# Run-node table moved from the edge-table stage into the projection stage, with per-copy counting of the transposed-block evacuations

A Trainium2 kernel in raw Bass, reviewed for correctness before it was run.

## The reference

~~~python
import numpy as np
import jax
import jax.numpy as jnp
def _softmax(x, axis=-1):
    return jax.nn.softmax(x, axis=axis)
def _gelu(x):
    return jax.nn.gelu(x, approximate=True)
def _silu(x):
    return jax.nn.silu(x)
def _sigmoid(x):
    return jax.nn.sigmoid(x)
def _layernorm(x, axis=-1, eps=1e-05):
    m = jnp.mean(x, axis=axis, keepdims=True)
    v = jnp.var(x, axis=axis, keepdims=True)
    return (x - m) / jnp.sqrt(v + eps)
def _scatter_add(tgt, idx, src, axis=0):
    return tgt.at[idx].add(src)
def _segment_sum(src, seg, n):
    return jax.ops.segment_sum(src, seg, n)
kernel_name = 'mk_gnn_resnorm_d1_gnn_r8_388573'
def setup_inputs(seed: int=0):
    np.random.seed(seed)
    _w = jnp.asarray
    def _rec_inputs():
        import jax
        import jax.numpy as jnp
        _gk = jax.random.key(seed)
        x = -6.415e-05 + 1 * jax.random.normal(jax.random.fold_in(_gk, 1), (6250, 512), jnp.float32)
        _s = jax.random.randint(jax.random.fold_in(_gk, 2), (50000,), 0, 6250, jnp.int32)
        _d = jax.random.randint(jax.random.fold_in(_gk, 3), (50000,), 0, 6250, jnp.int32)
        _loop = jnp.arange(6250, dtype=jnp.int32)
        src = jnp.concatenate([_s, _d, _loop])
        dst = jnp.concatenate([_d, _s, _loop])
        _o = jnp.argsort(dst, stable=True)
        src = src[_o]
        dst = dst[_o]
        return (x, src, dst)
    x, src, dst = _rec_inputs()
    def _L0_gnn_setup():
        import jax, jax.numpy as jnp
        import numpy as np
        N, E, DM, H, DFF = (2500, 80000, 512, 8, 256)
        DK = DM // H
        def _layernorm(x, g, b, eps=1e-05):
            mu = jnp.mean(x, axis=-1, keepdims=True)
            var = jnp.mean(jnp.square(x - mu), axis=-1, keepdims=True)
            return (x - mu) * jax.lax.rsqrt(var + eps) * g + b
        key = jax.random.key(seed)
        ks = jax.random.split(key, 12)
        s = 0.02
        h = jax.random.normal(ks[0], (N, DM), dtype=jnp.float32)
        src = jax.random.randint(ks[1], (E,), 0, N, dtype=jnp.int32)
        dst = jnp.sort(jax.random.randint(ks[2], (E,), 0, N, dtype=jnp.int32))
        return {'h': h, 'src': src, 'dst': dst, 'Wq': jax.random.normal(ks[3], (DM, DM), dtype=jnp.float32) * s, 'Wk': jax.random.normal(ks[4], (DM, DM), dtype=jnp.float32) * s, 'Wv': jax.random.normal(ks[5], (DM, DM), dtype=jnp.float32) * s, 'Wo': jax.random.normal(ks[6], (DM, DM), dtype=jnp.float32) * s, 'ln1_g': jnp.ones((DM,), jnp.float32), 'ln1_b': jnp.zeros((DM,), jnp.float32), 'ln2_g': jnp.ones((DM,), jnp.float32), 'ln2_b': jnp.zeros((DM,), jnp.float32), 'W1': jax.random.normal(ks[7], (DM, DFF), dtype=jnp.float32) * s, 'b1': jnp.zeros((DFF,), jnp.float32), 'W2': jax.random.normal(ks[8], (DFF, DM), dtype=jnp.float32) * s, 'b2': jnp.zeros((DM,), jnp.float32)}
    _L0_gnn_all = _L0_gnn_setup()
    _L0_gnn_in = {k: v for k, v in _L0_gnn_all.items() if k in ('Wq', 'Wk', 'Wv', 'Wo', 'ln1_g', 'ln1_b', 'ln2_g', 'ln2_b', 'W1', 'b1', 'W2', 'b2')}
    del _L0_gnn_all
    return {'x': x, 'src': src, 'dst': dst, 'L0_gnn_Wq': _L0_gnn_in['Wq'], 'L0_gnn_Wk': _L0_gnn_in['Wk'], 'L0_gnn_Wv': _L0_gnn_in['Wv'], 'L0_gnn_Wo': _L0_gnn_in['Wo'], 'L0_gnn_ln1_g': _L0_gnn_in['ln1_g'], 'L0_gnn_ln1_b': _L0_gnn_in['ln1_b'], 'L0_gnn_ln2_g': _L0_gnn_in['ln2_g'], 'L0_gnn_ln2_b': _L0_gnn_in['ln2_b'], 'L0_gnn_W1': _L0_gnn_in['W1'], 'L0_gnn_b1': _L0_gnn_in['b1'], 'L0_gnn_W2': _L0_gnn_in['W2'], 'L0_gnn_b2': _L0_gnn_in['b2']}
def reference(x, src, dst, L0_gnn_Wq, L0_gnn_Wk, L0_gnn_Wv, L0_gnn_Wo, L0_gnn_ln1_g, L0_gnn_ln1_b, L0_gnn_ln2_g, L0_gnn_ln2_b, L0_gnn_W1, L0_gnn_b1, L0_gnn_W2, L0_gnn_b2):
    import jax
    import jax.numpy as jnp
    def _L0_gnn_ref(h, src, dst, Wq, Wk, Wv, Wo, ln1_g, ln1_b, ln2_g, ln2_b, W1, b1, W2, b2):
        import jax, jax.numpy as jnp
        import numpy as np
        N, E, DM, H, DFF = (2500, 80000, 512, 8, 256)
        DK = DM // H
        def _layernorm(x, g, b, eps=1e-05):
            mu = jnp.mean(x, axis=-1, keepdims=True)
            var = jnp.mean(jnp.square(x - mu), axis=-1, keepdims=True)
            return (x - mu) * jax.lax.rsqrt(var + eps) * g + b
        n = h.shape[0]
        q = (h @ Wq).reshape(n, H, DK)
        k = (h @ Wk).reshape(n, H, DK)
        v = (h @ Wv).reshape(n, H, DK)
        e = jnp.einsum('ehd,ehd->eh', k[src], q[dst]) / np.sqrt(DK).astype(np.float32)
        m = jax.ops.segment_max(e, dst, num_segments=n)
        ex = jnp.exp(e - m[dst])
        z = jax.ops.segment_sum(ex, dst, num_segments=n)
        attn = ex / z[dst]
        a = jax.ops.segment_sum(attn[:, :, None] * v[src], dst, num_segments=n)
        a = a.reshape(n, DM)
        o = a @ Wo
        x = _layernorm(h + o, ln1_g, ln1_b)
        f = jax.nn.relu(x @ W1 + b1) @ W2 + b2
        return _layernorm(x + f, ln2_g, ln2_b)
    x = _layernorm(x + _L0_gnn_ref(x, src, dst, L0_gnn_Wq, L0_gnn_Wk, L0_gnn_Wv, L0_gnn_Wo, L0_gnn_ln1_g, L0_gnn_ln1_b, L0_gnn_ln2_g, L0_gnn_ln2_b, L0_gnn_W1, L0_gnn_b1, L0_gnn_W2, L0_gnn_b2), axis=-1)
    return x
_drawn_inputs = setup_inputs
def setup_inputs(seed=0):
    import zlib
    import numpy as np
    out = dict(_drawn_inputs(seed))
    spreads = {'L0_gnn_ln1_g': (1.0, 0.2),
     'L0_gnn_ln1_b': (0.0, 0.1),
     'L0_gnn_ln2_g': (1.0, 0.2),
     'L0_gnn_ln2_b': (0.0, 0.1),
     'L0_gnn_b1': (0.0, 0.752),
     'L0_gnn_b2': (0.0, 0.1)}
    factors = {'L0_gnn_Wq': 8.0, 'L0_gnn_Wk': 8.0}
    for name, (base, spread) in spreads.items():
        noise = np.random.default_rng([zlib.crc32(name.encode()), seed]).standard_normal(out[name].shape)
        drawn = base * np.exp(spread * noise) if base else spread * noise
        out[name] = jnp.asarray(drawn.astype(out[name].dtype))
    for name, factor in factors.items():
        out[name] = (out[name] * factor).astype(out[name].dtype)
    return out
~~~

## The kernel before

This version passed the check below.

Parts that the change does not touch are left out, as marked.

~~~python
import concourse.bass as bass
from concourse import mybir
from contextlib import ExitStack
N, E, DM, H, DFF = 6250, 106250, 512, 8, 256
DK = DM // H
P = 128
GT = 8
NSLOT = 3
GROUPS = 105
TILES = GROUPS * GT
BLOCKS, BROWS = 7, 120
FULL_ROWS = E // P
TAIL = E % P
LAST_ROWS = FULL_ROWS - (BLOCKS - 1) * BROWS
NT = (N + P - 1) // P
LAST_START = N - P
W = DM + 2 * H
FEW = P // GT
MORE = P - FEW
NULL_A = TILES * FEW
NULL_MORE = TILES * MORE
NULL_B = TILES
BIG = 1.0e30
FAR = 1.0e6
EPS = 1e-5
assert TILES * P >= E and GROUPS % NSLOT == 0 and BLOCKS * BROWS == TILES
class Chain:
    def __init__(self, eng, sem):
        self.eng, self.sem, self.base, self.n = eng, sem, 0, 0
    def __call__(self, ins):
        ins.then_inc(self.sem, 1)
        self.n += 1
        self.eng.wait_ge(self.sem, self.base + self.n)
def build(nc, x, src, dst, Wq, Wk, Wv, Wo, ln1_g, ln1_b, ln2_g, ln2_b, W1, b1, W2, b2, out):
    f32, i32, f32r, bf16 = mybir.dt.float32, mybir.dt.int32, mybir.dt.float32r, mybir.dt.bfloat16
    ALU, ACT, AX = mybir.AluOpType, mybir.ActivationFunctionType, mybir.AxisListType
    ds = bass.ds
    with ExitStack() as ctx:
        def sb(name, shape, dt=f32, scope=ctx):
            return scope.enter_context(nc.sbuf_tensor(name, shape, dt))
        in_use = []
        def sem(name):
            in_use.append(nc.alloc_semaphore(name=name))
# ... lines 44 to 48 left out
        def dram(name, shape, dt=f32):
            return nc.dram_tensor(name, shape, dt).ap()
# ... lines 51 to 59 left out
        bank = [ctx.enter_context(nc.psum_tensor(f"bank{i}", [P, 512], f32)) for i in range(8)]
# ... lines 61 to 63 left out
        iota_row = sb("iota_row", [P, P])
        edge_nodes = sb("edge_nodes", [P, TILES, 2], i32)
        edge_runs = sb("edge_runs", [P, TILES, 2])
        run_nodes = sb("run_nodes", [P, GROUPS], i32)
        group_runs = sb("group_runs", [P, GT])
        minus_p = sb("minus_p", [P, 1])
        first_dst = sb("first_dst", [P, TILES])
        node_id = sb("node_id", [P, NT])
        node_rows = sb("node_rows", [P, NT, 3], i32)
        most_runs = sb("most_runs", [P, 1], i32)
        early = ctx.enter_context(ExitStack())
        w_high = [sb(n, [P, 4, DM], f32r, early) for n in ("wq_high", "wk_high", "wv_high")]
        w_rest = [sb(n, [P, 4, DM], f32r, early) for n in ("wq_rest", "wk_rest", "wv_rest")]
        with ExitStack() as st:
            w_sb = [sb(n, [P, 4, DM], f32, st) for n in ("wq_sb", "wk_sb", "wv_sb")]
            weights_in = [sem(f"weights_in{m}") for m in range(3)]
            w_high_ready, w_split = sem("w_high_ready"), sem("w_split")
            dst_i = sb("dst_i", [BROWS, BLOCKS, P], i32, st)
            src_i = sb("src_i", [BROWS, BLOCKS, P], i32, st)
            dst_f = sb("dst_f", [BROWS, BLOCKS, P], f32, st)
            src_f = sb("src_f", [BROWS, BLOCKS, P], f32, st)
            begins = sb("begins", [BROWS, BLOCKS, 132], f32, st)
            breaks = sb("breaks", [BROWS, BLOCKS, 132], f32, st)
            runs = sb("runs", [BROWS, BLOCKS, P], f32, st)
            keys = sb("keys", [BROWS, BLOCKS, P], f32, st)
            keys_b = sb("keys_b", [BROWS, BLOCKS, P], bf16, st)
            begin_dst = sb("begin_dst", [BROWS, BLOCKS, P], f32, st)
            hit = sb("hit", [BROWS, BLOCKS, P], f32, st)
            run_dst = sb("run_dst", [BROWS, BLOCKS, FEW], f32, st)
            run_id = sb("run_id", [BROWS, FEW], f32, st)
            missing = sb("missing", [BROWS, BLOCKS, FEW], f32, st)
            run_turn = sb("run_turn", [GROUPS, P], f32, st)
            row_i = sb("row_i", [BROWS, 1], i32, st)
            row_key = sb("row_key", [BROWS, 1], f32, st)
            most_f = sb("most_f", [P, 1], f32, st)
            last_f = sb("last_f", [P, GROUPS, GT], f32, st)
            starts = sb("starts", [BROWS, BLOCKS, P], f32, st)
            ones = sb("ones", [BROWS, P], f32, st)
            first_row = sb("first_row", [1, TILES], f32, st)
            null_row = sb("null_row", [1, W], f32, st)
            padded = sem("padded")
            edges_in = sem("edges_in")
            consts = sem("consts")
            tabled = sem("tabled")
            rows_ready = sem("rows_ready")
            turned = sem("turned")
            turned_used = sem("turned_used")
            first_ready = sem("first_ready")
            spread = sem("spread")
            d1 = sem("d1")
            runs_stored = sem("runs_stored")
            runs_back = sem("runs_back")
            runs_turned = sem("runs_turned")
            with nc.Block() as block:
                @block.sync
                def _(sp):
                    sp.wait_ge(padded, 2)
                    for dram_list, rows in ((src, src_i), (dst, dst_i)):
                        whole = (BLOCKS - 1) * BROWS * P
                        sp.dma_start(rows[:, 0:BLOCKS - 1, :], dram_list[0:whole].rearrange(
                            "(b p j) -> p b j", p=BROWS, j=P)).then_inc(edges_in, 16)
                        sp.dma_start(rows[0:LAST_ROWS, BLOCKS - 1, :], dram_list[whole:FULL_ROWS * P].rearrange(
                            "(p j) -> p j", j=P)).then_inc(edges_in, 16)
                        sp.dma_start(rows[LAST_ROWS:LAST_ROWS + 1, BLOCKS - 1, 0:TAIL],
                                     dram_list[FULL_ROWS * P:E].rearrange("(p j) -> p j", p=1)).then_inc(edges_in, 16)
                    for m, w in enumerate((Wq, Wk, Wv)):
                        sp.dma_start(w_sb[m][:, :, :], w.rearrange("(c p) n -> p c n", p=P)).then_inc(weights_in[m], 16)
                    sp.wait_ge(rows_ready, 5)
                    sp.dma_start(run_rows.rearrange("(b p) f -> p b f", p=BROWS), run_dst[:, :, :]).then_inc(runs_stored, 16)
                    sp.wait_ge(runs_stored, 16)
                    sp.dma_start(run_turn[:, :], run_rows.rearrange("(g t) f -> g (t f)", t=GT)).then_inc(runs_back, 16)
                    sp.dma_start(key_rows.rearrange("(b p) f -> p b f", p=BROWS), keys_b[:, :, :]).then_inc(tabled, 16)
                    by_head = breaks_rows.rearrange("(b p h) f -> h p b f", p=BROWS, h=H)
                    for h in range(H):
                        sp.dma_start(by_head[h], breaks[:, :, :]).then_inc(tabled, 16)
                    sp.dma_start(starts_rows.rearrange("(b p) f -> p b f", p=BROWS), starts[:, :, :]).then_inc(tabled, 16)
                    sp.dma_start(parts[NULL_A:NULL_A + 1, :], null_row[:, :]).then_inc(tabled, 16)
                    sp.dma_start(firsts[NULL_B:NULL_B + 1, :], null_row[:, :]).then_inc(tabled, 16)
                    sp.wait_ge(tabled, 12 * 16)
                @block.gpsimd
                def _(g):
                    chain = Chain(g, consts)
                    chain(g.memset(ident[:, :], 0.0))
                    chain(g.affine_select(out=ident[:, :], in_=ident[:, :], compare_op=ALU.not_equal, fill=1.0,
                                          base=0, pattern=[[-1, P]], channel_multiplier=1))
                    chain(g.memset(ones_row[:, :], 1.0))
# ... lines 150 to 173 left out
                def _(v):
# ... lines 175 to 177 left out
                    chain(v.memset(null_row[:, :], 0.0))
                    v.memset(null_row[:, DM + H:W], -BIG).then_inc(rows_ready, 1)
                    chain(v.memset(ones[:, :], 1.0))
                    chain(v.memset(begins[:, :, :], 1.0))
# ... lines 182 to 186 left out
                    v.tensor_scalar(out=breaks[:, :, :], in0=begins[:, :, :], scalar1=-BIG, scalar2=None,
                                    op0=ALU.mult).then_inc(rows_ready, 1)
                    chain(v.tensor_scalar(out=starts[:, :, :], in0=begins[:, :, 0:P], scalar1=-FAR, scalar2=FAR,
                                          op0=ALU.mult, op1=ALU.add))
                    chain(v.tensor_tensor(out=starts[:, :, :], in0=starts[:, :, :], in1=dst_f[:, :, :], op=ALU.add))
                    v.memset(starts[:, :, 0:1], FAR).then_inc(rows_ready, 1)
                    for b in range(BLOCKS):
                        chain(v.tensor_tensor_scan(out=runs[:, b, :], data0=ones[:, :], data1=begins[:, b, 0:P],
                                                   initial=-1.0, op0=ALU.mult, op1=ALU.add))
                    v.wait_ge(consts, 11)
                    chain(v.tensor_scalar(out=row_i[:, :], in0=row_i[:, :], scalar1=GT - 1, scalar2=None,
                                          op0=ALU.bitwise_and))
                    chain(v.tensor_copy(row_key[:, :], row_i[:, :]))
                    chain(v.tensor_scalar(out=row_key[:, :], in0=row_key[:, :], scalar1=float(FEW), scalar2=None,
                                          op0=ALU.mult))
                    chain(v.tensor_scalar(out=keys[:, :, :], in0=runs[:, :, :], scalar1=row_key[:, 0:1], scalar2=None,
                                          op0=ALU.add))
                    v.tensor_copy(keys_b[:, :, :], keys[:, :, :]).then_inc(rows_ready, 1)
                    chain(v.tensor_tensor(out=begin_dst[:, :, :], in0=begins[:, :, 0:P], in1=dst_f[:, :, :], op=ALU.mult))
                    for r in range(FEW):
                        chain(v.scalar_tensor_tensor(out=hit[:, :, :], in0=runs[:, :, :], scalar=float(r),
                                                     in1=begin_dst[:, :, :], op0=ALU.is_equal, op1=ALU.mult))
                        chain(v.tensor_reduce(out=run_dst[:, :, r], in_=hit[:, :, :], axis=AX.X, op=ALU.add))
                    for b in range(BLOCKS):
                        chain(v.tensor_scalar(out=missing[:, b, :], in0=run_id[:, :], scalar1=runs[:, b, P - 1:P],
                                              scalar2=FAR, op0=ALU.is_gt, op1=ALU.mult))
                    v.tensor_tensor(out=run_dst[:, :, :], in0=run_dst[:, :, :], in1=missing[:, :, :],
                                    op=ALU.add).then_inc(rows_ready, 1)
                    for b in range(BLOCKS):
                        v.wait_ge(turned, b + 1)
                        t = bank[b % 2][:, 0:4 * BROWS].rearrange("p (a t) -> p a t", a=4)
                        cols = slice(b * BROWS, (b + 1) * BROWS)
                        chain(v.tensor_copy(edge_nodes[:, cols, 0], t[:, 0, :]))
                        chain(v.tensor_scalar(out=edge_nodes[:, cols, 1], in0=t[:, 1, :], scalar1=float(N - 1),
                                              scalar2=None, op0=ALU.min))
                        chain(v.tensor_copy(edge_runs[:, cols, 0], t[:, 2, :]))
                        chain(v.tensor_copy(edge_runs[:, cols, 1], t[:, 3, :]))
                        v.tensor_copy(first_row[:, cols], t[0:1, 1, :]).then_inc(turned_used, 1)
                    v.wait_ge(spread, 1)
                    half = TILES // 2
                    chain(v.tensor_copy(first_dst[:, 0:half], bank[2][:, 0:half]))
                    chain(v.tensor_copy(first_dst[:, half:TILES], bank[3][:, 0:half]))
                    chain(v.tensor_tensor(out=last_f[96:P, :, :],
                                          in0=edge_runs[96:P, :, 0].rearrange("p (g t) -> p g t", t=GT),
                                          in1=group_runs[96:P, :].unsqueeze(1).to_broadcast([32, GROUPS, GT]),
                                          op=ALU.subtract))
                    chain(v.tensor_reduce(out=most_f[96:P, :], in_=last_f[96:P, :, :], axis=AX.XY, op=ALU.max))
                    chain(v.tensor_copy(most_runs[96:P, :], most_f[96:P, :]))
                    v.wait_ge(runs_turned, 1)
                    chain(v.tensor_copy(run_nodes[:, :], bank[4][:, 0:GROUPS]))
                @block.tensor
                def _(pe):
                    pe.wait_ge(consts, 11)
                    pe.wait_ge(d1, 12 + BLOCKS)
                    for b in range(BLOCKS):
                        if b >= 2:
                            pe.wait_ge(turned_used, b - 1)
                        for a, rows in enumerate((src_f[:, b, :], dst_f[:, b, :], keys[:, b, :], begins[:, b, 0:P])):
                            last = pe.transpose(bank[b % 2][:, a * BROWS:(a + 1) * BROWS], rows, ident[0:BROWS, 0:BROWS])
                        last.then_inc(turned, 1)
                    pe.wait_ge(turned_used, BLOCKS)
                    half = TILES // 2
                    pe.matmul(bank[2][:, 0:half], ones_row[:, :], first_row[:, 0:half], start=True, stop=True)
                    pe.matmul(bank[3][:, 0:half], ones_row[:, :], first_row[:, half:TILES], start=True,
                              stop=True).then_inc(spread, 1)
                    pe.wait_ge(runs_back, 16)
                    pe.transpose(bank[4][:, 0:GROUPS], run_turn[:, :], ident[0:GROUPS, 0:GROUPS]).then_inc(runs_turned, 1)
        end_of_stage()
        with ExitStack() as st:
            xt = [sb(f"xt{i}", [P, DM], f32, st) for i in range(2)]
            xT_high = [sb(f"xT_high{i}", [P, 4, P], f32r, st) for i in range(2)]
            xT_rest = [sb(f"xT_rest{i}", [P, 4, P], f32r, st) for i in range(2)]
            q_out = [sb(f"q_out{i}", [P, DM], f32, st) for i in range(2)]
            kv_out = [sb(f"kv_out{i}", [P, 2 * DM], f32, st) for i in range(2)]
            below = sb("below", [P, TILES], f32, st)
            nid = [sb(f"nid{i}", [P, 1], f32, st) for i in range(2)]
# ... lines 263 to 274 left out
            q_ready = sem("q_ready")
            k_ready = sem("k_ready")
            v_ready = sem("v_ready")
            q_stored = [sem(f"q_stored{i}") for i in range(2)]
            kv_stored = [sem(f"kv_stored{i}") for i in range(2)]
            tile_ready = sem("tile_ready")
            go = sem("go")
            row_in = [sem(f"row_in{i}") for i in range(2)]
            d2 = sem("d2")
            def rows_at(t):
                return slice(LAST_START, N) if isinstance(t, int) and t == NT - 1 else ds(t * P, P)
            def steps(eng, one):
                one(0, 0)
                one(1, 1)
                with eng.Fori(2, NT - 2, 2) as t:
                    one(t, 0)
                    one(t + 1, 1)
                one(NT - 1, 0)
            def nth(t, par):
                return t - par + 2
            with nc.Block() as block:
                @block.sync
                def _(sp):
# ... lines 298 to 303 left out
                            sp.wait_ge(q_stored[1], 8 * (NT - 1))
                            sp.wait_ge(kv_stored[1], 8 * (NT - 1))
                        sp.wait_ge(q_ready, t + 1)
                        sp.dma_start(q_rows[rows_at(t), :], q_out[par][:, :]).then_inc(q_stored[par], 16)
                        sp.wait_ge(k_ready, t + 1)
                        sp.wait_ge(v_ready, t + 1)
                        sp.dma_start(kv_rows[rows_at(t), :], kv_out[par][:, :]).then_inc(kv_stored[par], 16)
                    load(0, 0)
                    load(1, 1)
                    with sp.Fori(2, NT - 2, 2) as t:
                        load(t, 0)
                        store(t - 2, 0)
                        load(t + 1, 1)
                        store(t - 1, 1)
                    load(NT - 1, 0)
                    store(NT - 3, 0)
                    store(NT - 2, 1)
                    store(NT - 1, 0)
                    sp.wait_ge(q_stored[0], 16 * (NT // 2 + 1))
                    sp.wait_ge(kv_stored[0], 16 * (NT // 2 + 1))
                @block.tensor
                def _(pe):
                    def turn(t, par):
                        pe.wait_ge(x_in[par], 8 * nth(t, par))
                        if not isinstance(t, int) or t >= 2:
                            pe.wait_ge(xT_ready, t - 1)
                        for c in range(4):
                            last = pe.transpose(bank[par][:, c * P:(c + 1) * P], xt[par][:, c * P:(c + 1) * P], ident[:, :])
                        last.then_inc(x_turned, 1)
                    def project(t, par):
# ... lines 334 to 347 left out
                    project(0, 0)
                    with pe.Fori(2, NT - 2, 2) as t:
                        turn(t, 0)
                        project(t - 1, 1)
                        turn(t + 1, 1)
                        project(t, 0)
                    turn(NT - 1, 0)
                    project(NT - 2, 1)
                    project(NT - 1, 0)
                @block.scalar
                def _(act):
                    def evacuate(t, par):
                        late = not isinstance(t, int) or t >= 2
                        act.wait_ge(qkv_done, 3 * t + 1)
                        if late:
                            act.wait_ge(q_stored[par], 8 * nth(t, par) - 16)
                        act.activation(q_out[par][:, :], bank[2 + 3 * par][:, :], ACT.Copy,
                                       scale=1.0 / DK ** 0.5).then_inc(q_ready, 1)
                        act.wait_ge(qkv_done, 3 * t + 2)
# ... lines 367 to 389 left out
                def _(v):
                    chain = Chain(v, d2)
                    def rest_xT(t, par):
                        v.wait_ge(xT_high_ready, t + 1)
                        if not isinstance(t, int) or t >= 2:
                            v.wait_ge(qkv_done, 3 * t - 3)
                        v.tensor_tensor(out=xT_rest[par][:, :, :], in0=bank[par][:, :].rearrange("p (c n) -> p c n", c=4),
                                        in1=xT_high[par][:, :, :].bitcast(f32), op=ALU.subtract).then_inc(xT_ready, 1)
                    def count_tiles(t, par):
                        chain(v.tensor_copy(nid[par][:, :], node_id[:, ds(t, 1)]))
                        for a, op in ((0, ALU.is_lt), (1, ALU.is_le)):
# ... lines 401 to 407 left out
                        v.tensor_copy(tile_f[par][:, :], tile_f[par][:, :]).then_inc(tile_ready, 1)
                    def count_runs(t, par):
                        v.wait_ge(row_in[par], 8 * nth(t, par))
                        for a, op in ((0, ALU.is_lt), (1, ALU.is_le)):
                            chain(v.tensor_scalar(out=below[:, 0:P], in0=row_of[par][:, :], scalar1=nid[par][:, 0:1],
                                                  scalar2=None, op0=op))
                            chain(v.tensor_reduce(out=cnt[par][:, a:a + 1], in_=below[:, 0:P], axis=AX.X, op=ALU.add))
                        chain(v.tensor_copy(counts[:, ds(t, 1), 2:4], cnt[par][:, :].unsqueeze(1)))
                    COUNT = 8 + 5
                    rest_xT(0, 0)
                    rest_xT(1, 1)
                    count_tiles(0, 0)
                    count_tiles(1, 1)
                    count_runs(0, 0)
                    before = chain.n
                    with v.Fori(2, NT - 2, 2) as t:
                        for k in range(2):
                            chain.base, chain.n = (t + k - 2) * COUNT + before, 0
                            rest_xT(t + k, k)
                            count_tiles(t + k, k)
                            count_runs(t + k - 1, 1 - k)
                            assert chain.n == COUNT
                    chain.base, chain.n = 0, before + (NT - 3) * COUNT
                    rest_xT(NT - 1, 0)
                    count_tiles(NT - 1, 0)
                    count_runs(NT - 2, 1)
                    count_runs(NT - 1, 0)
                    chain(v.tensor_tensor(out=used[:, :, 0], in0=counts[:, :, 3], in1=counts[:, :, 2], op=ALU.is_gt))
                    chain(v.tensor_tensor(out=used[:, :, 1], in0=counts[:, :, 1], in1=counts[:, :, 0], op=ALU.is_gt))
                    chain(v.tensor_scalar(out=over[:, :], in0=counts[:, :, 3], scalar1=float(FEW), scalar2=None,
                                          op0=ALU.is_ge))
                    chain(v.tensor_tensor(out=used[:, :, 2], in0=used[:, :, 0], in1=over[:, :], op=ALU.mult))
                    chain(v.tensor_tensor(out=used[:, :, 0], in0=used[:, :, 0], in1=used[:, :, 2], op=ALU.subtract))
                    for a, rows, run_0, none in ((0, FEW, 0, NULL_A), (2, MORE, FEW, NULL_MORE)):
                        chain(v.tensor_scalar(out=row_f[:, :, a], in0=counts[:, :, 0], scalar1=float(rows),
                                              scalar2=float(-rows - run_0 - none), op0=ALU.mult, op1=ALU.add))
                        chain(v.tensor_tensor(out=row_f[:, :, a], in0=row_f[:, :, a], in1=counts[:, :, 3], op=ALU.add))
                    chain(v.tensor_scalar(out=row_f[:, :, 1], in0=counts[:, :, 1], scalar1=float(-1 - NULL_B),
                                          scalar2=None, op0=ALU.add))
                    chain(v.tensor_tensor(out=row_f[:, :, :], in0=row_f[:, :, :], in1=used[:, :, :], op=ALU.mult))
                    for a, none in ((0, NULL_A), (1, NULL_B), (2, NULL_MORE)):
                        chain(v.tensor_scalar(out=row_f[:, :, a], in0=row_f[:, :, a], scalar1=float(none), scalar2=None,
                                              op0=ALU.add))
                    chain(v.tensor_copy(node_rows[:, :, :], row_f[:, :, :]))
                @block.gpsimd
                def _(g):
                    top = g.to_reg(TILES - 1)
                    def fetch(t, par):
                        g.wait_ge(tile_ready, t + 1)
                        g.sem_inc(go, 1)
                        g.indirect_dma_start(out=row_of[par][:, :], out_offset=None, in_=starts_rows[:, :],
                                             in_offset=bass.IndirectOffsetOnAxis(ap=tile_i[par][:, 0:1], axis=0),
                                             bounds_check=top, oob_is_err=False).then_inc(row_in[par], 16)
                    steps(g, fetch)
        early.close()
        end_of_stage()
        with ExitStack() as st:
            kv = [sb(f"g_kv{i}", [P, GT, 2 * DM], f32, st) for i in range(NSLOT)]
            qd = [sb(f"g_qd{i}", [P, DM], f32, st) for i in range(4)]
# ... lines 467 to 513 left out
            with nc.Block() as block:
                @block.gpsimd
                def _(g):
                    with g.If(g.value_load(most_runs[P - 1:P, 0:1]) >= FEW):
                        top = g.to_reg(N - 1)
                        def gather(s, k):
                            if late(s, NSLOT):
                                g.wait_ge(wv_ready, (s - (NSLOT - 1)) * GT)
                                g.sem_inc(issue, 1)
                            g.tensor_copy(idx[k][:, :, :], edge_nodes[:, ds(s * GT, GT), :]).then_inc(idx_ready, 1)
                            g.wait_ge(idx_ready, s + 1)
                            g.sem_inc(issue, 1)
# ... lines 526 to 537 left out
                def _(v):
                    with v.If(v.value_load(most_runs[P - 1:P, 0:1]) >= FEW):
# ... lines 540 to 546 left out
                        def reduce(s, k, j):
# ... lines 548 to 550 left out
                            v.tensor_reduce(out=score[k][:, j, :],
                                            in_=prod[(k * GT + j) % 3][:, :].rearrange("p (h d) -> p h d", h=H),
                                            axis=AX.X, op=ALU.add).then_inc(score_done, 1)
                        def scans(s, k, r):
                            turned = bank[3][0:GT * H, 0:P]
# ... lines 556 to 567 left out
                        def subtract(s, k):
# ... lines 569 to 573 left out
                            v.tensor_tensor(out=below_peak[k][:, :, :], in0=score[k][:, :, :], in1=m,
                                            op=ALU.subtract).then_inc(below_ready, 1)
                            v.tensor_copy(runs_g[k][:, :, :], edge_runs[:, ds(s * GT, GT), :]).then_inc(runs_ready, 1)
                            v.wait_ge(runs_ready, s + 1)
                            v.tensor_tensor(out=zm[k][:, :, H:2 * H], in0=m,
                                            in1=runs_g[k][:, :, 1:2].to_broadcast([P, GT, H]), op=ALU.mult).then_inc(m_ready, 1)
                        def weigh(s, k, j):
                            if late(s, 1) or j >= 4:
                                v.wait_ge(zsum_done, s * GT + (j - 3))
                            v.tensor_scalar(out=pick[j % 4][:, :], in0=iota_row[:, :], scalar1=float(FEW * j),
                                            scalar2=runs_g[k][:, j, 0:1], op0=ALU.add, op1=ALU.is_equal).then_inc(pick_ready, 1)
                            if j == 0:
                                v.wait_ge(z_ready, s + 1)
# ... lines 587 to 615 left out
                def _(pe):
                    with pe.If(pe.value_load(most_runs[P - 1:P, 0:1]) >= FEW):
                        def turn_scores(s, k):
# ... lines 619 to 622 left out
                            pe.transpose(bank[3][0:GT * H, 0:P], score[k][:, :, :].rearrange("p t h -> p (t h)"),
                                         ident[:, :]).then_inc(score_turned, 1)
                        def turn_back(s, k):
                            pe.wait_ge(peak_done, s + 1)
                            if late(s, 1):
                                pe.wait_ge(m_ready, s)
                            pe.sem_inc(pe_turn, 1)
                            pe.transpose(bank[4][:, 0:GT * H], peak[0][:, :], ident[0:GT * H, 0:GT * H]).then_inc(peak_back, 1)
                        def sums(s, k, j):
                            pe.wait_ge(wv_ready, s * GT + (j + 1))
# ... lines 633 to 678 left out
                def _(sp):
                    with sp.If(sp.value_load(most_runs[P - 1:P, 0:1]) >= FEW):
# ... lines 681 to 684 left out
                        def store(s, k, j):
                            sp.wait_ge(part_ready, s * (2 * GT) + (2 * j + 2))
                            sp.dma_start(parts[ds((s * GT + j) * FEW, FEW), :], part_sb[j % 4][0:FEW, :]).then_inc(part_out[j % 4], 16)
                            sp.dma_start(more_parts[ds((s * GT + j) * MORE, MORE), :], part_sb[j % 4][FEW:P, :]).then_inc(part_more[j % 4], 16)
                        load_breaks(0, 0)
                        def step(s, k):
# ... lines 691 to 706 left out
        with ExitStack() as st:
# ... lines 708 to 727 left out
            KEY, TURNS, EXPANDED, SUMS, SMALL = bank[0], bank[1], bank[2:4], bank[4:6], bank[6:8]
# ... lines 729 to 740 left out
            ACT_TILES, POOL_TILES, DVE_TILES = (0, 2, 4, 6), (1, 3, 5), (7,)
            AHEAD, BEHIND = 2, 2
            STEPS = GROUPS + BEHIND
            UNROLL = NSLOT * 2
# ... lines 745 to 766 left out
            with nc.Block() as block:
                @block.sync
                def _(sp):
# ... lines 770 to 786 left out
                    with usual(sp):
# ... lines 788 to 790 left out
                        for n in range(NSLOT):
                            sp.wait_ge(part_out[n], 16 * (GROUPS // NSLOT))
                @block.gpsimd
                def _(g):
                    def gather_queries(a, top):
                        if a.past(NSLOT):
                            g.wait_ge(prod_done, a.tiles(-(NSLOT - 1) * GT))
                            g.wait_ge(q_split, a.s - (NSLOT - 1))
                            g.sem_inc(issue, 1)
                        g.tensor_copy(q_idx[a.slot][:, :], run_nodes[:, ds(a.s, 1)]).then_inc(idx_ready, 1)
                        g.tensor_copy(idx[a.slot][:, :, :], edge_nodes[:, ds(a.tiles(0), GT), 0:1]).then_inc(idx_ready, 1)
                        g.wait_ge(idx_ready, a.s * 2 + 2)
                        g.sem_inc(issue, 1)
# ... lines 804 to 905 left out
                def _(pe):
# ... lines 907 to 926 left out
                    def turn_scores(b):
# ... lines 928 to 931 left out
                        pe.transpose(TURNS[0:GT * H, 0:P], score[b.slot][:, :, :].rearrange("p t h -> p (t h)"),
                                     ident[:, :]).then_inc(score_turned, 1)
                    def turn_back(b):
                        pe.wait_ge(peak_done, b.s + 1)
                        if b.past(1):
                            pe.wait_ge(m_ready, b.s)
                        pe.sem_inc(pe_turn, 1)
                        pe.transpose(TURNS[:, P:P + GT * H], peak[:, :], ident[0:GT * H, 0:GT * H]).then_inc(peak_back, 1)
                    def sums(b, j):
                        for tiles, weighed in ((ACT_TILES, wv_act), (POOL_TILES, wv_pool), (DVE_TILES, wv_dve)):
# ... lines 942 to 974 left out
                def _(v):
# ... lines 976 to 986 left out
                    def reduce(c, j):
# ... lines 988 to 990 left out
                        v.tensor_reduce(out=score[c.slot][:, j, :], in_=heads(prod[(c.slot * GT + j) % 3][:, :]),
                                        axis=AX.X, op=ALU.add).then_inc(score_done, 1)
                    def scans(b):
                        v.wait_ge(score_turned, b.s + 1)
# ... lines 995 to 1016 left out
                    def make_picks(b):
                        if b.past(NSLOT):
                            v.wait_ge(zsum_done, b.tiles(-(NSLOT - 1) * GT))
                        v.tensor_tensor(out=pick[b.slot][:, :, :], in0=iota_row[:, :].unsqueeze(1).to_broadcast([P, GT, P]),
                                        in1=runs_g[b.slot][:, :, 0:1].to_broadcast([P, GT, P]),
                                        op=ALU.is_equal).then_inc(pick_ready, 1)
                    def weigh(b, j):
                        v.wait_ge(z_ready, b.s + 1)
# ... lines 1025 to 1029 left out
                    def step(i, k):
                        a, b, c = Group(i, k, 1), Group(i, k, -1), Group(i, k, 0)
                        plan = "p0 copy p1 scans r0 p2 r1 subtract p3 r2 p4 r3 picks p5 r4 p6 r5 weigh p7 r6 split r7"
                        for p in plan.split():
# ... lines 1034 to 1041 left out
                            if p == "copy":
                                v.tensor_copy(runs_g[b.slot][:, :, :],
                                              edge_runs[:, ds(b.tiles(0), GT), :]).then_inc(runs_ready, 1)
                            if p == "scans":
                                scans(b)
# ... lines 1047 to 1064 left out
        with ExitStack() as st:
# ... lines 1066 to 1068 left out
            CT = [sb(f"CT{c}", [P, TILES], f32, st) for c in range(4)]
# ... lines 1070 to 1091 left out
            with nc.Block() as block:
# ... lines 1093 to 1116 left out
                def _(pe):
                    pe.wait_ge(c_in, 16)
                    for b in range(BLOCKS):
# ... lines 1120 to 1125 left out
                        pe.transpose(bank[2 + b % 2][0:H, 256:256 + BROWS], crow[:, b, DM + H:W],
                                     ident[0:BROWS, 0:BROWS]).then_inc(c_turned, 1)
                    pe.wait_ge(head_ready, 3)
                    pe.wait_ge(c_taken, 6 * BLOCKS)
# ... lines 1130 to 1139 left out
                    for b in range(BLOCKS):
# ... lines 1141 to 1145 left out
                        pe.transpose(bank[2 + b % 2][0:BROWS, 0:H], zrun[:, cols], ident[0:H, 0:H])
                        pe.transpose(bank[2 + b % 2][0:BROWS, H:2 * H], mrun[:, cols], ident[0:H, 0:H]).then_inc(back, 1)
                @block.scalar
                def _(act):
# ... lines 1150 to 1153 left out
                def _(v):
                    chain = Chain(v, d4)
                    for b in range(BLOCKS):
                        v.wait_ge(c_turned, b + 1)
                        cols = slice(b * BROWS, (b + 1) * BROWS)
                        for c in range(4):
                            v.tensor_copy(CT[c][:, cols], bank[b % 2][:, c * BROWS:(c + 1) * BROWS]).then_inc(c_taken, 1)
                        v.tensor_copy(zT[:, cols], bank[2 + b % 2][0:H, 0:BROWS]).then_inc(c_taken, 1)
                        v.tensor_copy(mT[:, cols], bank[2 + b % 2][0:H, 256:256 + BROWS]).then_inc(c_taken, 1)
                    v.wait_ge(c_taken, 6 * BLOCKS)
                    chain(v.memset(same[:, 0:1], 0.0))
# ... lines 1165 to 1173 left out
                    v.tensor_scalar(out=keep[:, :], in0=keep[:, :], scalar1=0.0, scalar2=None,
                                    op0=ALU.min).then_inc(diff_ready, 1)
                    v.tensor_tensor(out=take[:, :], in0=mT[:, :], in1=mrun[:, :], op=ALU.subtract).then_inc(diff_ready, 1)
                    v.wait_ge(exp_ready, 2)
# ... lines 1178 to 1198 left out
        with ExitStack() as st:
# ... lines 1200 to 1234 left out
            STEPS = NT + FINISH
# ... lines 1236 to 1549 left out
_INS = ['x', 'src', 'dst', 'L0_gnn_Wq', 'L0_gnn_Wk', 'L0_gnn_Wv', 'L0_gnn_Wo', 'L0_gnn_ln1_g', 'L0_gnn_ln1_b',
        'L0_gnn_ln2_g', 'L0_gnn_ln2_b', 'L0_gnn_W1', 'L0_gnn_b1', 'L0_gnn_W2', 'L0_gnn_b2']
_OUTS = [((6250, 512), 'float32')]
def kernel(**inputs):
# ... lines 1554 to 1559 left out
    for name in _INS:
        a = _np.ascontiguousarray(inputs[name])
        arrays[f"in_{name}_dram"] = a
        args.append(nc.dram_tensor(f"in_{name}_dram", a.shape, _mybir.dt.from_np(a.dtype), kind="ExternalInput").ap())
    for i, (shape, dtype) in enumerate(_OUTS):
        dt = _mybir.dt.from_np(_np.dtype(dtype))
        args.append(nc.dram_tensor(f"out_{i}_dram", shape, dt, kind="ExternalOutput").ap())
# ... lines 1567 to 1570 left out
~~~

## The change

The table that names each run's destination node takes sixteen compare-and-reduce passes on the Vector engine, and the first stage had to wait for all of them. The change keeps `runs`, `begin_dst` and their companions alive through the second stage. There it interleaves one pass with each of the node tiles 2 to 17, does the DRAM round trip in the middle of the projection stream, and transposes the result at the end through `bank[1]`. In the first stage, the five copies out of each transposed block no longer wait on one another. Each adds one to `turned_used`, and the waits are scaled by five.

~~~diff
--- before.py
+++ after.py
@@ -71,8 +71,15 @@
         node_id = sb("node_id", [P, NT])
         node_rows = sb("node_rows", [P, NT, 3], i32)
         most_runs = sb("most_runs", [P, 1], i32)
         early = ctx.enter_context(ExitStack())
+        runs = sb("runs", [BROWS, BLOCKS, P], f32, early)
+        begin_dst = sb("begin_dst", [BROWS, BLOCKS, P], f32, early)
+        hit = sb("hit", [BROWS, BLOCKS, P], f32, early)
+        run_dst = sb("run_dst", [BROWS, BLOCKS, FEW], f32, early)
+        run_id = sb("run_id", [BROWS, FEW], f32, early)
+        missing = sb("missing", [BROWS, BLOCKS, FEW], f32, early)
+        run_turn = sb("run_turn", [GROUPS, P], f32, early)
         w_high = [sb(n, [P, 4, DM], f32r, early) for n in ("wq_high", "wk_high", "wv_high")]
         w_rest = [sb(n, [P, 4, DM], f32r, early) for n in ("wq_rest", "wk_rest", "wv_rest")]
         with ExitStack() as st:
             w_sb = [sb(n, [P, 4, DM], f32, st) for n in ("wq_sb", "wk_sb", "wv_sb")]
@@ -83,17 +90,10 @@
             dst_f = sb("dst_f", [BROWS, BLOCKS, P], f32, st)
             src_f = sb("src_f", [BROWS, BLOCKS, P], f32, st)
             begins = sb("begins", [BROWS, BLOCKS, 132], f32, st)
             breaks = sb("breaks", [BROWS, BLOCKS, 132], f32, st)
-            runs = sb("runs", [BROWS, BLOCKS, P], f32, st)
             keys = sb("keys", [BROWS, BLOCKS, P], f32, st)
             keys_b = sb("keys_b", [BROWS, BLOCKS, P], bf16, st)
-            begin_dst = sb("begin_dst", [BROWS, BLOCKS, P], f32, st)
-            hit = sb("hit", [BROWS, BLOCKS, P], f32, st)
-            run_dst = sb("run_dst", [BROWS, BLOCKS, FEW], f32, st)
-            run_id = sb("run_id", [BROWS, FEW], f32, st)
-            missing = sb("missing", [BROWS, BLOCKS, FEW], f32, st)
-            run_turn = sb("run_turn", [GROUPS, P], f32, st)
             row_i = sb("row_i", [BROWS, 1], i32, st)
             row_key = sb("row_key", [BROWS, 1], f32, st)
             most_f = sb("most_f", [P, 1], f32, st)
             last_f = sb("last_f", [P, GROUPS, GT], f32, st)
@@ -110,11 +110,8 @@
             turned_used = sem("turned_used")
             first_ready = sem("first_ready")
             spread = sem("spread")
             d1 = sem("d1")
-            runs_stored = sem("runs_stored")
-            runs_back = sem("runs_back")
-            runs_turned = sem("runs_turned")
             with nc.Block() as block:
                 @block.sync
                 def _(sp):
                     sp.wait_ge(padded, 2)
@@ -127,12 +124,9 @@
                         sp.dma_start(rows[LAST_ROWS:LAST_ROWS + 1, BLOCKS - 1, 0:TAIL],
                                      dram_list[FULL_ROWS * P:E].rearrange("(p j) -> p j", p=1)).then_inc(edges_in, 16)
                     for m, w in enumerate((Wq, Wk, Wv)):
                         sp.dma_start(w_sb[m][:, :, :], w.rearrange("(c p) n -> p c n", p=P)).then_inc(weights_in[m], 16)
-                    sp.wait_ge(rows_ready, 5)
-                    sp.dma_start(run_rows.rearrange("(b p) f -> p b f", p=BROWS), run_dst[:, :, :]).then_inc(runs_stored, 16)
-                    sp.wait_ge(runs_stored, 16)
-                    sp.dma_start(run_turn[:, :], run_rows.rearrange("(g t) f -> g (t f)", t=GT)).then_inc(runs_back, 16)
+                    sp.wait_ge(rows_ready, 4)
                     sp.dma_start(key_rows.rearrange("(b p) f -> p b f", p=BROWS), keys_b[:, :, :]).then_inc(tabled, 16)
                     by_head = breaks_rows.rearrange("(b p h) f -> h p b f", p=BROWS, h=H)
                     for h in range(H):
                         sp.dma_start(by_head[h], breaks[:, :, :]).then_inc(tabled, 16)
@@ -202,27 +196,19 @@
                     chain(v.tensor_scalar(out=keys[:, :, :], in0=runs[:, :, :], scalar1=row_key[:, 0:1], scalar2=None,
                                           op0=ALU.add))
                     v.tensor_copy(keys_b[:, :, :], keys[:, :, :]).then_inc(rows_ready, 1)
                     chain(v.tensor_tensor(out=begin_dst[:, :, :], in0=begins[:, :, 0:P], in1=dst_f[:, :, :], op=ALU.mult))
-                    for r in range(FEW):
-                        chain(v.scalar_tensor_tensor(out=hit[:, :, :], in0=runs[:, :, :], scalar=float(r),
-                                                     in1=begin_dst[:, :, :], op0=ALU.is_equal, op1=ALU.mult))
-                        chain(v.tensor_reduce(out=run_dst[:, :, r], in_=hit[:, :, :], axis=AX.X, op=ALU.add))
-                    for b in range(BLOCKS):
-                        chain(v.tensor_scalar(out=missing[:, b, :], in0=run_id[:, :], scalar1=runs[:, b, P - 1:P],
-                                              scalar2=FAR, op0=ALU.is_gt, op1=ALU.mult))
-                    v.tensor_tensor(out=run_dst[:, :, :], in0=run_dst[:, :, :], in1=missing[:, :, :],
-                                    op=ALU.add).then_inc(rows_ready, 1)
                     for b in range(BLOCKS):
                         v.wait_ge(turned, b + 1)
                         t = bank[b % 2][:, 0:4 * BROWS].rearrange("p (a t) -> p a t", a=4)
                         cols = slice(b * BROWS, (b + 1) * BROWS)
-                        chain(v.tensor_copy(edge_nodes[:, cols, 0], t[:, 0, :]))
-                        chain(v.tensor_scalar(out=edge_nodes[:, cols, 1], in0=t[:, 1, :], scalar1=float(N - 1),
-                                              scalar2=None, op0=ALU.min))
-                        chain(v.tensor_copy(edge_runs[:, cols, 0], t[:, 2, :]))
-                        chain(v.tensor_copy(edge_runs[:, cols, 1], t[:, 3, :]))
+                        v.tensor_copy(edge_nodes[:, cols, 0], t[:, 0, :]).then_inc(turned_used, 1)
+                        v.tensor_scalar(out=edge_nodes[:, cols, 1], in0=t[:, 1, :], scalar1=float(N - 1),
+                                        scalar2=None, op0=ALU.min).then_inc(turned_used, 1)
+                        v.tensor_copy(edge_runs[:, cols, 0], t[:, 2, :]).then_inc(turned_used, 1)
+                        v.tensor_copy(edge_runs[:, cols, 1], t[:, 3, :]).then_inc(turned_used, 1)
                         v.tensor_copy(first_row[:, cols], t[0:1, 1, :]).then_inc(turned_used, 1)
+                    v.wait_ge(turned_used, 5 * BLOCKS)
                     v.wait_ge(spread, 1)
                     half = TILES // 2
                     chain(v.tensor_copy(first_dst[:, 0:half], bank[2][:, 0:half]))
                     chain(v.tensor_copy(first_dst[:, half:TILES], bank[3][:, 0:half]))
@@ -231,27 +217,23 @@
                                           in1=group_runs[96:P, :].unsqueeze(1).to_broadcast([32, GROUPS, GT]),
                                           op=ALU.subtract))
                     chain(v.tensor_reduce(out=most_f[96:P, :], in_=last_f[96:P, :, :], axis=AX.XY, op=ALU.max))
                     chain(v.tensor_copy(most_runs[96:P, :], most_f[96:P, :]))
-                    v.wait_ge(runs_turned, 1)
-                    chain(v.tensor_copy(run_nodes[:, :], bank[4][:, 0:GROUPS]))
                 @block.tensor
                 def _(pe):
                     pe.wait_ge(consts, 11)
                     pe.wait_ge(d1, 12 + BLOCKS)
                     for b in range(BLOCKS):
                         if b >= 2:
-                            pe.wait_ge(turned_used, b - 1)
+                            pe.wait_ge(turned_used, 5 * (b - 1))
                         for a, rows in enumerate((src_f[:, b, :], dst_f[:, b, :], keys[:, b, :], begins[:, b, 0:P])):
                             last = pe.transpose(bank[b % 2][:, a * BROWS:(a + 1) * BROWS], rows, ident[0:BROWS, 0:BROWS])
                         last.then_inc(turned, 1)
-                    pe.wait_ge(turned_used, BLOCKS)
+                    pe.wait_ge(turned_used, 5 * BLOCKS)
                     half = TILES // 2
                     pe.matmul(bank[2][:, 0:half], ones_row[:, :], first_row[:, 0:half], start=True, stop=True)
                     pe.matmul(bank[3][:, 0:half], ones_row[:, :], first_row[:, half:TILES], start=True,
                               stop=True).then_inc(spread, 1)
-                    pe.wait_ge(runs_back, 16)
-                    pe.transpose(bank[4][:, 0:GROUPS], run_turn[:, :], ident[0:GROUPS, 0:GROUPS]).then_inc(runs_turned, 1)
         end_of_stage()
         with ExitStack() as st:
             xt = [sb(f"xt{i}", [P, DM], f32, st) for i in range(2)]
             xT_high = [sb(f"xT_high{i}", [P, 4, P], f32r, st) for i in range(2)]
@@ -280,8 +262,11 @@
             tile_ready = sem("tile_ready")
             go = sem("go")
             row_in = [sem(f"row_in{i}") for i in range(2)]
             d2 = sem("d2")
+            run_dst_ready, runs_stored, runs_back, runs_turned = (
+                sem(n) for n in ("run_dst_ready", "runs_stored", "runs_back", "runs_turned"))
+            FIRST = 2 + FEW
             def rows_at(t):
                 return slice(LAST_START, N) if isinstance(t, int) and t == NT - 1 else ds(t * P, P)
             def steps(eng, one):
                 one(0, 0)
@@ -309,13 +294,22 @@
                         sp.wait_ge(v_ready, t + 1)
                         sp.dma_start(kv_rows[rows_at(t), :], kv_out[par][:, :]).then_inc(kv_stored[par], 16)
                     load(0, 0)
                     load(1, 1)
-                    with sp.Fori(2, NT - 2, 2) as t:
+                    def pair(t):
                         load(t, 0)
                         store(t - 2, 0)
                         load(t + 1, 1)
                         store(t - 1, 1)
+                    for t in range(2, FIRST + 4, 2):
+                        pair(t)
+                    sp.wait_ge(run_dst_ready, 1)
+                    sp.dma_start(run_rows.rearrange("(b p) f -> p b f", p=BROWS), run_dst[:, :, :]).then_inc(runs_stored, 16)
+                    pair(FIRST + 4)
+                    sp.wait_ge(runs_stored, 16)
+                    sp.dma_start(run_turn[:, :], run_rows.rearrange("(g t) f -> g (t f)", t=GT)).then_inc(runs_back, 16)
+                    with sp.Fori(FIRST + 6, NT - 2, 2) as t:
+                        pair(t)
                     load(NT - 1, 0)
                     store(NT - 3, 0)
                     store(NT - 2, 1)
                     store(NT - 1, 0)
@@ -353,8 +347,10 @@
                         project(t, 0)
                     turn(NT - 1, 0)
                     project(NT - 2, 1)
                     project(NT - 1, 0)
+                    pe.wait_ge(runs_back, 16)
+                    pe.transpose(bank[1][:, 0:GROUPS], run_turn[:, :], ident[0:GROUPS, 0:GROUPS]).then_inc(runs_turned, 1)
                 @block.scalar
                 def _(act):
                     def evacuate(t, par):
                         late = not isinstance(t, int) or t >= 2
@@ -418,17 +414,30 @@
                     rest_xT(1, 1)
                     count_tiles(0, 0)
                     count_tiles(1, 1)
                     count_runs(0, 0)
+                    for t in range(2, FIRST):
+                        r = t - 2
+                        rest_xT(t, t % 2)
+                        count_tiles(t, t % 2)
+                        count_runs(t - 1, 1 - t % 2)
+                        chain(v.scalar_tensor_tensor(out=hit[:, :, :], in0=runs[:, :, :], scalar=float(r),
+                                                     in1=begin_dst[:, :, :], op0=ALU.is_equal, op1=ALU.mult))
+                        chain(v.tensor_reduce(out=run_dst[:, :, r], in_=hit[:, :, :], axis=AX.X, op=ALU.add))
+                    for b in range(BLOCKS):
+                        chain(v.tensor_scalar(out=missing[:, b, :], in0=run_id[:, :], scalar1=runs[:, b, P - 1:P],
+                                              scalar2=FAR, op0=ALU.is_gt, op1=ALU.mult))
+                    v.tensor_tensor(out=run_dst[:, :, :], in0=run_dst[:, :, :], in1=missing[:, :, :],
+                                    op=ALU.add).then_inc(run_dst_ready, 1)
                     before = chain.n
-                    with v.Fori(2, NT - 2, 2) as t:
+                    with v.Fori(FIRST, NT - 2, 2) as t:
                         for k in range(2):
-                            chain.base, chain.n = (t + k - 2) * COUNT + before, 0
+                            chain.base, chain.n = (t + k - FIRST) * COUNT + before, 0
                             rest_xT(t + k, k)
                             count_tiles(t + k, k)
                             count_runs(t + k - 1, 1 - k)
                             assert chain.n == COUNT
-                    chain.base, chain.n = 0, before + (NT - 3) * COUNT
+                    chain.base, chain.n = 0, before + (NT - 1 - FIRST) * COUNT
                     rest_xT(NT - 1, 0)
                     count_tiles(NT - 1, 0)
                     count_runs(NT - 2, 1)
                     count_runs(NT - 1, 0)
@@ -448,8 +457,10 @@
                     for a, none in ((0, NULL_A), (1, NULL_B), (2, NULL_MORE)):
                         chain(v.tensor_scalar(out=row_f[:, :, a], in0=row_f[:, :, a], scalar1=float(none), scalar2=None,
                                               op0=ALU.add))
                     chain(v.tensor_copy(node_rows[:, :, :], row_f[:, :, :]))
+                    v.wait_ge(runs_turned, 1)
+                    chain(v.tensor_copy(run_nodes[:, :], bank[1][:, 0:GROUPS]))
                 @block.gpsimd
                 def _(g):
                     top = g.to_reg(TILES - 1)
                     def fetch(t, par):
~~~

## The check

The check is the build for the chip, then a run in the instruction-level simulator with its race detector on. The run must end, and the outputs must be finite and agree with the reference within bounds. The ways it can end:

A. it passes
B. a data race: two accesses to the same memory (SBUF, PSUM or DRAM) that nothing orders, a PSUM bank conflict among them
C. a semaphore race: a wait that different increments can meet, or an increment or clear that is not ordered with a wait and can change what the wait sees
D. deadlock or hang: instructions wait on each other for ever, whether the build finds the cycle, the simulator stops, or the run times out
E. NaN or inf turns up in an output or on the way
F. wrong values: finite, but they differ from the reference by more than the check allows
G. a read of memory that was never written or still holds another tile's data, or an access out of bounds
H. the build refuses the kernel: no space, an operand or instruction that the hardware rules do not allow, or a check of the builder such as low-precision accumulation
I. the chip stops the program with an error

## The review, before the run

**`turned_used` (stage 1).** Five increments per block over 7 blocks give 35. PE waits `5 * (b - 1)` for b = 2..6, so bank `b % 2` is rewritten only after all five reads of block b-2. All increments come from the in-order Vector queue. The kernel already counts this way with `c_taken`, waiting for `6 * BLOCKS`. PE waits for 35 before it reads `first_row`. DVE waits for 35 itself before `last_f` reads `edge_runs`, which replaces the dropped chain waits.

**Unchained writes.** `edge_nodes[:, cols, 0]` and `[:, cols, 1]` interleave in memory and now have no wait between them, as do the two `edge_runs` copies. Their elements are disjoint. This is a fault only if the detector compares bounding ranges. The eight `by_head[h]` DMAs already write interleaved DRAM rows with nothing between them, which suggests exact footprints.

**`rows_ready`, `tabled`, `d1`.** The remaining `rows_ready` increments are `null_row`, `breaks`, `starts` and `keys_b`, four in all, and SP waits for 4. `tabled` is 1+8+1+1+1 = 12 DMAs, as waited. The code was removed after `keys`, so `pe.wait_ge(d1, 12 + BLOCKS)` keeps its meaning.

**Lifetimes.** `runs`, `begin_dst` and `run_id` are written in stage 1 and read in stage 2, across the end of the block and `end_of_stage()`. They live in `early`, which closes after stage 2 and outlives the inner `st`. Stage 2 gains about 12 KiB per partition next to 48 KiB of split weights and roughly 30 KiB of tiles, so space is ample.

**SP trips.** NT = 49 and FIRST = 18. `range(2, 22, 2)` covers pairs 2..20, then `pair(22)`, then `Fori(24, 47, 2)` covers 24..46. Every pair from 2 to 46 occurs once. The span 23 is odd like the old 45, so loop termination is unchanged in kind.

**DVE trips and chain.** Python steps cover t = 2..17 with r = 0..15. `before` is 21 + 16·15 + 7 = 268. `Fori(18, 47, 2)` makes 15 trips of two steps. The base `(t + k - FIRST) * COUNT + before` starts at 268 and grows by 13 per step. The tail uses `NT - 1 - FIRST` = 30 steps, which matches. Parities `t % 2` and `1 - t % 2` agree with the old loop. The final unchained `run_dst` add increments its own semaphore, so d2 is not disturbed.

**Deadlock.** Before waiting on `run_dst_ready`, SP issues `store(19, 1)`. That needs the projection of tile 19, hence `rest_xT(19)`, which DVE reaches only after the `run_dst` add. Up to there DVE needs loads only to tile 17, which SP has issued. DVE waits on nothing from the round trip until `runs_turned` at its very end. No cycle exists.

**DRAM round trip.** SP waits for `runs_stored` 16 before reading `run_rows`. PE waits for `runs_back` 16 before reading `run_turn`. Each semaphore carries one DMA. 840×16 values fill all of 105×128, so nothing unwritten is transposed.

**`bank[1]` reuse.** Its last earlier user is tile 47, read for the high part and then by `rest_xT(47, 1)`. PE's `project(NT - 1, 0)` consumes `xT_rest` of tile 48, so it must follow the 49th `xT_ready`, which follows both reads. Projection outputs use banks 2 to 7. DVE reads `bank[1]` only after `runs_turned`, and PE does nothing more.

**`hit` and `run_dst`.** Every pass is chained, so the reduce sees the finished `hit` and the next pass cannot overwrite it early.

**Numerics.** Operands, dtypes and values are unchanged, including FAR for missing runs.

The least trusted place is the five unchained, interleaved copies in the stage 1 block loop, followed by the `bank[1]` ordering, which rests on a wait in `project` that is not shown.

A 87%, B 5%, C 2%, D 2%, E 0.5%, F 1.5%, G 1%, H 0.5%, I 0.5%

Forecast: A.

## The result

The version passed the check.

## Which parts matter

Each of these was run through the same check:

- the change without its part at lines 114 to 214 (from `runs_stored = sem("runs_stored")`) of the kernel before: was refused by the build ("AssertionError: semaphore name "runs_stored" already allocated /   line 1593, in kernel: build(nc, *args) /   line 281, in build: run_dst_ready, runs_stored, runs_back, runs_turned = (")
- the change without its part at lines 313 to 357 (from `with sp.Fori(2, NT - 2, 2) as t:`) of the kernel before: deadlocked ("DeadlockException: Deadlock detected! / simulate(): machine quiescent with 6 timeline(s) still parked — deadlock: /   core 0 I-1590: parked on SemWait { wait: SyncWait { sync_type: semaphore, id: 121, ant_name: Some("runs_turned"), wait_mode: sem_ge_imm, wait_value: Some(1), wait_reg: None }, receive_overhead_ns: 7 }")

## Why

The version passed the build and the simulator with its race detector on. The reasons below come from the code. The two runs with a part left out confirm only part of them.

**Counting by five.** The copies out of `bank[b % 2]` used to wait on one another through `chain`. Now each carries `.then_inc(turned_used, 1)`, so a block adds 5 and seven blocks add 35. PE waits `5 * (b - 1)` before it rewrites a bank. At b = 2 that is 5, all of block 0's reads. Every increment comes from Vector instructions in program order, so the value 5 has one meaning. Keeping the old `b - 1` would have let PE overwrite `bank[0]` after the first of five reads. Keeping `BLOCKS` before the matmuls would have left a wait for 7 that the loop's wait for 25 at b = 6 already meets, so the last two blocks' columns of `first_row` could still be unwritten. Neither slip was run.

**Reading back on the same engine.** `last_f` reads `edge_runs`, which Vector wrote without chain waits. The new `v.wait_ge(turned_used, 5 * BLOCKS)` stands between. The Trainium skill's page "VectorE: DVE Perf Modes" says that program order on that engine does not make a read after a write safe, so a wait must stand there. The next line, `v.wait_ge(spread, 1)`, implies the same order, because PE issues the matmul that raises `spread` after its own wait for 35; the new line states it directly. The two strided copies into `edge_nodes` touch disjoint elements, and the race detector accepted them.

**Chain numbers in stage 2.** Before the loop `chain.n` is 21 + 16·15 + 7 = 268. `v.Fori(FIRST, NT - 2, 2)` runs 18, 20, ..., 46, which is 15 trips or 30 steps of 13. The base `(t + k - FIRST) * COUNT + before` starts at 268, and the tail base uses `NT - 1 - FIRST` = 30. With the old `- 2`, the first wait in the loop would have been for 16·13 + 268 + 1 = 477 while the count stood at 269, a hang. That was not run.

**The round trip.** SP waits `run_dst_ready`, stores, runs `pair(FIRST + 4)`, waits `runs_stored` and loads `run_turn`. At the end of its stream PE waits `runs_back` and transposes. At the end of its own stream Vector waits `runs_turned`. Each semaphore carries one increment event. Before the wait on `run_dst_ready`, SP has issued loads to tile 21 and stores to tile 19, and the last `run_dst` pass sits beside tile 17. So Vector needs nothing that SP issues after that wait in order to reach the `run_dst` add.

One run bears on this. Leaving out lines 313 to 357 of the kernel before takes away both SP's round trip and PE's final transpose. That run deadlocked with a wait for `runs_turned` at 1. The only waiter is Vector's `v.wait_ge(runs_turned, 1)`, and the only incrementer is PE's removed transpose, so nothing could meet it. The message names one of six parked timelines; the others are not shown.

**`bank[1]`.** Its last earlier use is tile 47. `rest_xT(47, 1)` reads it after `v.wait_ge(xT_high_ready, t + 1)`, and tile 48 follows in the same queue. PE's transpose comes after `project(NT - 1, 0)`. The printed wait in `turn`, `t - 1` = 47 for tile 48, covers reads only up to tile 46. The order therefore rests on a wait inside `project`, which is left out above. The pass agrees with it.

**Lifetimes.** The moved tensors add about 12 KiB per partition to `early`, which closes after stage 2. The build accepted this.

**What is not settled.** Leaving out lines 114 to 214 was refused only because the old `runs_stored` name was still allocated. It says nothing about the five-fold counts. No run tests a wait by itself, and no timing is shown.

## On a chip

The pass does not show how a chip behaves with the five `turned_used` copies issued back to back, each raising a semaphore with no wait between them. The skill's page "VectorE: DVE Perf Modes" records a trn2 bug in which high-rate semaphore increments from one engine can deadlock another, and advises kernels with dense completion increments from several engines to space them. Nothing shown says that this kernel reaches such a rate, and no chip run is shown.

## The review in hindsight

The forecast was right. What decided it was recounting each changed number: 35 for `turned_used`, 4 for `rows_ready`, 268 for `before`, 30 steps for the tail base, and SP's pairs 2 to 46 each once. The review also saw that the `bank[1]` order rests on a wait in `project`, and said that this line was not shown.

There is one real gap, in the deadlock paragraph. It says that up to the `run_dst` add "DVE needs loads only to tile 17". That is true of loads, but the code asks for more than loads. `rest_xT` waits `qkv_done` at `3 * t - 3`, so earlier projections must be done. ScalarE's `evacuate` waits on `q_stored`, so earlier stores must have landed. `count_runs` waits on GpSimd's fetch through `row_in`. For tile 17 all of these concern lower tiles, whose stores SP has issued before its wait, so the conclusion stands, but it was stated without being traced.

The doubt about interleaved unchained writes was fair and was weighed sensibly against the existing `by_head[h]` DMAs.

## What to carry to other kernels

When chained instructions become separately counted ones, check that none reads or overwrites what another writes, rescale every wait on that semaphore, on every engine, and put one full-count wait before the same engine reads the results back. When steps are peeled off a loop, recompute the base inside the loop and the base after it from the new first trip. When a round trip moves to another stage, follow each semaphore from its incrementer to its waiter: the run without the SP and PE lines deadlocked on `runs_turned`.
